# A change to a kernel

A Trainium2 kernel in raw Bass. Each change is traced through the code before it is run; then its result is given, and at the end why.

## The inputs

From the reference program:

~~~python
kernel_name = 'mk_xattn_ffn_d2_seqx_r4_d2b562'
~~~

The reference program's inputs, by name, type and shape:

~~~text
x: float32 [16, 128, 256]
ctx_1024: float32 [16, 128, 256]
L0_xattn_Wq: float32 [256, 256]
L0_xattn_Wk: float32 [256, 256]
L0_xattn_Wv: float32 [256, 256]
L0_xattn_Wo: float32 [256, 256]
L0_ffn_ln1_g: float32 [256]
L0_ffn_ln1_b: float32 [256]
L0_ffn_w1: float32 [1024, 256]
L0_ffn_b1: float32 [1024]
L0_ffn_ln2_g: float32 [1024]
L0_ffn_ln2_b: float32 [1024]
L0_ffn_w2: float32 [256, 1024]
L0_ffn_b2: float32 [256]
L1_xattn_ifgate_w: float32 [16, 768]
L1_xattn_ifgate_b: float32 [16]
L1_xattn_outnorm_w: float32 [256]
L1_ffn_weight: float32 [256, 256]
L1_ffn_gate_w: float32 [8, 256]
L1_ffn_lora_U: float32 [8, 16, 256]
L1_ffn_lora_V: float32 [8, 256, 16]
~~~

## The kernel

This version passes the check below. Parts that the changes do not touch are left out, as marked.

~~~python
from contextlib import ExitStack
import concourse.bass as bass
from concourse import mybir
F32 = mybir.dt.float32
BF16 = mybir.dt.bfloat16
ALU = mybir.AluOpType
ACT = mybir.ActivationFunctionType
AX_X = mybir.AxisListType.X
NB, S, D = 16, 128, 256
KC = D // 128
H0, DH0 = 16, 16
H1, DH1 = 8, 32
F = 1024
FC = F // 128
E, R = 8, 16
ER = E * R
NM = D + ER + E
EPS = 1e-5
MAGIC = 12582912.0
PARTS = 3
STACK = 6 * DH0
LOADED = 7 * 16
STORED = 2 * 16
GP = 2
NG = NB // GP
class Turn:
    def __init__(self, b, slot, used, first):
        self.b, self.slot, self.used, self.first = b, slot, used, first
def pipeline(eng, n, unroll, stages, turn, head=4):
    def fixed(t):
        if t < 0 or t >= n:
            return None
        return Turn(t, t % unroll, t // unroll, t)
    for t in range(head):
        turn(*[fixed(t - s) for s in range(stages)])
    with eng.Fori(head // unroll, n // unroll, 1) as j:
        for u in range(unroll):
            at = []
            for s in range(stages):
                back = u - s
                at.append(Turn(j * unroll + back, back % unroll, j + back // unroll, head))
            turn(*at)
    for t in range(n, n + stages - 1):
        turn(*[fixed(t - s) for s in range(stages)])
def done(eng, sem, at, count, per=1, extra=0):
    if isinstance(at.b, int) and per * (at.b + count) + extra <= 0:
        return
    eng.wait_ge(sem, (at.b + count) * per + extra)
class Chain:
    def __init__(self, eng, sem, per):
        self.eng, self.sem, self.per = eng, sem, per
    def start(self, at):
        self.base, self.n = at.b * self.per, 0
    def mark(self, ins):
        self.n += 1
        ins.then_inc(self.sem, 1)
        return self.base + self.n
    def link(self, ins):
        self.eng.wait_ge(self.sem, self.mark(ins))
    def end(self):
        assert self.n == self.per, (self.n, self.per)
def build(nc, A):
    ctx = ExitStack()
    with ctx:
        def sb(name, shape, dt=F32):
            return ctx.enter_context(nc.sbuf_tensor(name, shape, dt))
        def sem(name):
            return ctx.enter_context(nc.semaphore(name))
        scr_q = nc.dram_tensor("scr_q", [NG, PARTS, GP, 128, KC * S], BF16, kind="Internal").ap()
        scr_k = nc.dram_tensor("scr_k", [NG, PARTS, GP, 128, KC * S], BF16, kind="Internal").ap()
        X = sb("X", [128, NB, D])
        CTXT = sb("CTXT", [128, KC, NB * S])
        QT = sb("QT", [128, KC, NB * S])
# ... lines 74 to 76 left out
        w1f = sb("w1f", [128, KC, F]); w2f = sb("w2f", [128, FC, D])
        w1q = sb("w1q", [128, KC, F], BF16); w2q = sb("w2q", [128, FC, D], BF16)
        wg = sb("wg", [128, 2 * KC + KC, 2 * H1])
        wd = sb("wd", [128, KC, NM]); wlv = sb("wlv", [ER, D])
        rows = sb("rows", [128, 4 * D + 2 * H1 + 3 * F])
        ln1g, ln1b, b2r, gain = [rows[:, i * D:(i + 1) * D] for i in range(4)]
        ln2g, ln2b, b1r = [rows[:, 4 * D + i * F:4 * D + (i + 1) * F] for i in range(3)]
        gbias = rows[:, 4 * D + 3 * F:]
        identf = sb("identf", [128, 128]); identb = sb("identb", [128, 128], BF16)
        upper = sb("upper", [128, 128]); maskb = sb("maskb", [128, 128], BF16)
        onesf = sb("onesf", [128, 128]); mhalf = sb("mhalf", [128, H1])
        sel = sb("sel", [128, PARTS, NB, 4, H1], BF16)
        rowsel = sb("rowsel", [128, 4 * H1], BF16)
        wabs = sb("wabs", [128, 2]); wmean = sb("wmean", [128, 2])
        wscale = sb("wscale", [128, 2])
        spare = sb("spare", [128, 2])
        st = [sb(f"st{i}", [128, 12]) for i in range(2)]
        mv = [sb(f"mv{i}", [128, GP, 2]) for i in range(2)]
        ve = [sb(f"ve{i}", [128, GP]) for i in range(2)]
        rs = [sb(f"rs{i}", [128, GP]) for i in range(2)]
        lnb = [sb(f"lnb{i}", [128, GP, D]) for i in range(2)]
        lnT = [sb(f"lnT{i}", [128, KC, GP * S]) for i in range(2)]
        qpart = [sb(f"qpart{i}", [128, PARTS, GP, KC * S], BF16) for i in range(2)]
        kpart = [sb(f"kpart{i}", [128, PARTS, GP, KC * S], BF16) for i in range(2)]
        rest = [sb(f"rest{i}", [128, KC * GP * S]) for i in range(2)]
        qst = [sb(f"qst{i}", [128, H0, S], BF16) for i in range(2)]
        kst = [sb(f"kst{i}", [128, H0, S], BF16) for i in range(2)]
        cTb = [sb(f"cTb{i}", [128, KC, S]) for i in range(2)]
        vx = [sb(f"vx{i}", [128, H0, 32]) for i in range(2)]
        pT = sb("pT", [128, 4, 512])
        negm = sb("negm", [128, H0], BF16)
        negmT = [sb(f"negmT{i}", [H0, S], BF16) for i in range(2)]
        yT = sb("yT", [128, 512]); rl = sb("rl", [128, H0])
        yb = sb("yb", [128, D]); yT2 = sb("yT2", [128, KC, S])
        PS = ctx.enter_context(nc.psum_tensor("PS", [128, 8, 512], F32))
        s_wqk = sem("qk_weights_loaded"); s_w = sem("weights_loaded")
        s_const = sem("constants_ready"); s_cc = sem("constants_chain")
        s_wq = sem("ternary_chain")
        s_wsum = sem("weight_sums_ready"); s_wtot = sem("weight_totals_ready")
        s_tern = sem("ternary_ready")
        p_x = [sem(f"p_x_loaded{i}") for i in range(4)]
        p_st = sem("p_stats_chain"); p_ve = sem("p_variance_ready"); p_rs = sem("p_rstd_ready")
        p_ln = sem("p_ln_ready"); p_tr = sem("p_ln_transposed"); p_lnT = sem("p_lnT_ready")
        p_q = sem("p_q_projected"); p_k = sem("p_k_projected"); p_hi = sem("p_hi_ready")
        p_sp = sem("p_split_chain"); p_parts = sem("p_parts_ready")
        p_stored = [sem(f"p_parts_stored{i}") for i in range(2)]
        a_ld = [sem(f"a_stacks_loaded{i}") for i in range(2)]
        a_row = [sem(f"a_shift_row_written{i}") for i in range(2)]
# ... lines 125 to 131 left out
        x_v = A["x"].rearrange("b t d -> t b d")
        def chunks(w):
            return w.rearrange("(c p) n -> p c n", p=128)
        hb = [pT[:, 2 * i:2 * i + 2, :].rearrange("p a n -> p (a n)") for i in range(2)]
        gl = [qst[i][:].rearrange("p h t -> p (h t)").bitcast(F32) for i in range(2)]
        n2 = [kst[i][:].rearrange("p h t -> p (h t)").bitcast(F32) for i in range(2)]
        flat2 = w2f[:].rearrange("p c n -> p (c n)")
        u2 = flat2[:, 0:F]
        h2T = sb("h2T", [128, FC, S], BF16)
        junk = sb("junk", [128, F], BF16)
        t1 = sb("t1", [128, D]); h1 = sb("h1", [128, D]); u1 = sb("u1", [128, D])
        hT = sb("hT", [128, KC, S], BF16)
# ... lines 144 to 150 left out
        PRET = w1f[:].rearrange("p c n -> p (c n)")[0:2 * H1, :]
# ... lines 152 to 168 left out
        part = [sb(f"gpart{i}", [128, PARTS, S], BF16) for i in range(2)]
        APARTS = sb("APARTS", [128, 4, S], BF16); MPARTS = sb("MPARTS", [128, 4, S], BF16)
# ... lines 171 to 196 left out
        d_gT = sem("d_gatedT_ready"); d_l = sem("d_lora_done"); d_o = sem("d_out_ready")
        d_st = [sem(f"d_stored{i}") for i in range(2)]
        block = ctx.enter_context(nc.Block())
        @block.sync
        def _(sp):
            def load_group(g):
                if g >= 4:
                    sp.wait_ge(p_ln, g - 3)
                    sp.wait_ge(p_k, g - 3)
                rows_g, cols_g = slice(g * GP, (g + 1) * GP), slice(g * GP * S, (g + 1) * GP * S)
                sp.dma_start(X[:, rows_g, :], x_v[:, rows_g, :]).then_inc(p_x[g % 4], 16)
                sp.dma_start(CTXT[:, :, cols_g], ctxT_v[:, :, cols_g]).then_inc(p_x[g % 4], 16)
            def load_weights():
                for t, name in ((wvo, "wvo"), (w1f, "w1T"), (w2f, "w2T"), (wg, "wg"), (wd, "wd")):
                    sp.dma_start(t[:], chunks(A[name])).then_inc(s_w, 16)
                sp.dma_start(wlv[:], A["loraV"]).then_inc(s_w, 16)
                sp.dma_start(rows[:], A["rows"].partition_broadcast(128)).then_inc(s_w, 16)
            def store_parts(g):
                sp.wait_ge(p_parts, g + 1)
                for buf, scr in ((qpart, scr_q), (kpart, scr_k)):
                    sp.dma_start(scr[g].rearrange("n j p x -> p (n j) x"),
                                 buf[g % 2][:].rearrange("p n j x -> p (n j) x")).then_inc(p_stored[g % 2], 16)
            load_group(0)
            sp.dma_start(wqk[:], chunks(A["wqk"])).then_inc(s_wqk, 16)
            for g in range(1, 4):
                load_group(g)
            for g in range(NG):
                if g + 4 < NG:
                    load_group(g + 4)
                if g == NG - 5:
                    load_weights()
                store_parts(g)
            def load_stacks(at):
                done(sp, a_s2, at, -1, 4)
                done(sp, a_vm, at, -1)
                s = a_ld[at.slot]
                if isinstance(at.b, int):
                    g = at.b // GP
                    sp.wait_ge(p_stored[g % 2], (g // 2 + 1) * STORED)
                q, k = qst[at.slot], kst[at.slot]
                qd, kd = [scr[at.used, :, at.slot].rearrange("n (i h) x -> n i (h x)", i=DH0) for scr in (scr_q, scr_k)]
                for dst, src in ((q[0:48], qd[0:1].to_broadcast([3, DH0, H0 * S])), (k[0:48], kd),
                                 (q[48:80], qd[1:2].to_broadcast([2, DH0, H0 * S])), (k[48:80], kd[0:2]),
                                 (q[80:96], qd[2]), (k[80:96], kd[0])):
                    sp.dma_start(dst.rearrange("p h t -> p (h t)"), src).then_inc(s, 16)
                sp.dma_start(cTb[at.slot][:], ctxT_v[:, :, bass.ds(at.b * S, S)]).then_inc(s, 16)
            def write_shift_row(at):
                sp.wait_ge(a_n, at.b + 1)
                sp.dma_start(qst[at.slot][STACK:STACK + 1], negmT[at.slot][:]).then_inc(a_row[at.slot], 16)
            def turn_a(f, b):
                if f:
                    if not isinstance(f.b, int) and f.slot == 0:
                        for i in range(2):
                            sp.wait_ge(p_stored[i], NG // 2 * STORED)
                    load_stacks(f)
                if b:
                    write_shift_row(b)
            pipeline(sp, NB, 2, 2, turn_a)
            sp.wait_ge(c_z, 1)
            def load_c(at):
                done(sp, c_s, at, -1, 2)
                done(sp, c_pv, at, -1)
                s = c_ld[at.slot % 2]
                for h in range(4):
                    sp.dma_start(kBD[at.slot % 2][32 * h:32 * h + 32, h],
                                 ctxT_v[32 * h:32 * h + 32, :, bass.ds(at.b * S, S)]).then_inc(s, 16)
                sp.dma_start(vx2[at.slot % 2][:, :, 0:DH1],
                             A["ctx"][at.b].rearrange("t (h e) -> t h e", h=H1)).then_inc(s, 16)
            def store_out(at):
                sp.wait_ge(d_o, at.b + 1)
                sp.dma_start(A["out"][at.b], outb[at.slot % 2]).then_inc(d_st[at.slot % 2], 16)
            def turn_cd(a, _b, _c, _d, stored):
                if a:
                    load_c(a)
                if stored:
                    store_out(stored)
            pipeline(sp, NB, 4, 5, turn_cd)
            for i in range(2):
                sp.wait_ge(d_st[i], 16 * NB // 2)
        @block.gpsimd
        def _(pool):
            n = [0]
            def step(ins):
                n[0] += 1
                ins.then_inc(s_cc, 1)
                pool.wait_ge(s_cc, n[0])
            gp = nc.gpsimd
            step(gp.memset(mhalf[:], -0.5))
            for i in range(2):
                step(gp.memset(kst[i][STACK:STACK + 1], 1.0))
                step(gp.memset(vx[i][:, :, DH0:32], 0.0))
                step(gp.memset(vx[i][:, :, DH0:DH0 + 1], 1.0))
            step(gp.memset(sel[:], 0.0))
            step(gp.memset(identf[:], 0.0))
            step(gp.memset(onesf[:], 1.0))
            step(gp.affine_select(out=identf[:], in_=identf[:], compare_op=ALU.not_equal, fill=1.0, base=0,
                                  pattern=[[-1, 128]], channel_multiplier=1))
            step(gp.affine_select(out=upper[:], in_=onesf[:], compare_op=ALU.is_ge, fill=0.0, base=0,
                                  pattern=[[1, 128]], channel_multiplier=-1))
            step(gp.memset(maskb[:], 0.0))
            step(gp.affine_select(out=maskb[:], in_=maskb[:], compare_op=ALU.is_ge, fill=-30000.0, base=0,
                                  pattern=[[1, 128]], channel_multiplier=-1))
            step(gp.tensor_copy(identb[:], identf[:]))
            for k in range(PARTS):
                step(gp.tensor_copy(sel[:, k, :, k, :], identf[:].rearrange("p (b h) -> p b h", b=NB)))
            step(gp.memset(rowsel[:], 0.0))
            for k in range(4):
                v = rowsel[:].rearrange("p (b h) -> p b h", b=4)
                step(gp.affine_select(out=v, in_=v, compare_op=ALU.not_equal, fill=1.0, base=-8 * k,
                                      pattern=[[-32, 4], [-1, H1]], channel_multiplier=1))
            gp.memset(junk[:, 0:2], 0.0).then_inc(s_const, 1)
            for i in range(2):
                step(gp.memset(vx2[i][:, :, DH1:64], 1.0))
                step(gp.memset(kBD[i][:], 0.0))
            gp.memset(junk[:, 0:2], 0.0).then_inc(c_z, 1)
            def turn_p(f, _ln, _b):
                if f:
                    pool.wait_ge(p_ve, f.b + 1)
                    done(pool, p_ln, f, -1)
                    gp.tensor_tensor(rs[f.slot % 2][:], ve[f.slot % 2][:], mhalf[:, 0:GP], ALU.pow).then_inc(p_rs, 1)
            pipeline(pool, NG, 4, 3, turn_p)
            pool.wait_ge(s_w, 16 * 7)
            pool.wait_ge(a_x, NB)
            def turn_b(n, a, b, c, d, e, f):
                if c:
                    pool.wait_ge(b_g2, c.b + 1)
                    gp.tensor_tensor(n2[c.slot], n2[c.slot], ln2b, ALU.add).then_inc(b_h2, 1)
                if n:
                    pool.wait_ge(b_w1, n.b + 1)
                    gp.tensor_tensor(sm1[n.slot][:, 3:4], sm1[n.slot][:, 2:3], mhalf[:, 0:1], ALU.pow).then_inc(b_r1, 1)
                if b:
                    z = sm2[b.slot]
                    pool.wait_ge(b_w2, b.b + 1)
                    gp.tensor_tensor(z[:, 3:4], z[:, 2:3], mhalf[:, 0:1], ALU.pow).then_inc(b_r2, 1)
                    pool.wait_ge(b_r2, b.b + 1)
                    gp.tensor_tensor(z[:, 4:5], z[:, 0:1], z[:, 3:4], ALU.mult).then_inc(b_nb, 1)
                if c:
                    pool.wait_ge(b_u1, c.b + 1)
                    gp.tensor_tensor(X[:, c.b, :], X[:, c.b, :], b2r, ALU.add).then_inc(b_xb, 1)
                if b:
                    pool.wait_ge(b_n2, b.b + 1)
                    gp.tensor_tensor(n2[b.slot], n2[b.slot], ln2g, ALU.mult).then_inc(b_g2, 1)
                if d:
                    pool.wait_ge(b_w3, d.b + 1)
                    gp.tensor_tensor(sm4[d.slot][:, 3:4], sm4[d.slot][:, 2:3], mhalf[:, 0:1], ALU.pow).then_inc(b_r3, 1)
            pipeline(pool, NB, 2, 7, turn_b, head=6)
            def turn_cd(a, b, c, d):
                if c:
                    pool.wait_ge(d_w, c.b + 1)
                    gp.tensor_tensor(smd[:, 3:4], smd[:, 2:3], mhalf[:, 0:1], ALU.pow).then_inc(d_r, 1)
                if b:
                    pool.wait_ge(c_y, b.b + 1)
                    done(pool, c_x, b, 0)
                    gp.tensor_tensor(hd[:].rearrange("p (h e) -> p h e", h=H1), yc[:, :, 0:DH1],
                                     gain.rearrange("p (h e) -> p h e", h=H1), ALU.mult).then_inc(c_yg, 1)
                    pool.wait_ge(c_ms, b.b + 1)
                    gp.tensor_tensor(rr[:], ms[:], mhalf[:], ALU.pow).then_inc(c_rr, 1)
            pipeline(pool, NB, 4, 4, turn_cd)
        @block.vector
        def _(dve):
            v = nc.vector
            def take_wait(i=0):
                v.memset(spare[:, i:i + 1], 0.0)
            c1 = Chain(dve, p_st, 2)
            c2 = Chain(dve, p_sp, 4)
            def turn_p(f, a, b):
                if a:
                    dve.wait_ge(p_rs, a.b + 1)
                    done(dve, p_tr, a, -1)
                    for i in range(GP):
                        last = v.tensor_scalar(lnb[a.slot % 2][:, i, :], X[:, a.b * GP + i, :], mv[a.slot % 2][:, i, 0:1],
                                               rs[a.slot % 2][:, i:i + 1], ALU.subtract, ALU.mult)
                    last.then_inc(p_ln, 1)
                if f:
                    dve.wait_ge(p_x[f.slot], 32 * (f.used + 1))
                    c1.start(f)
                    v.bn_stats(st[f.slot % 2][:, 0:6], X[:, f.b * GP, :])
                    c1.link(v.bn_stats(st[f.slot % 2][:, 6:12], X[:, f.b * GP + 1, :]))
                    take_wait()
                    v.bn_aggr(mv[f.slot % 2][:, 0, :], st[f.slot % 2][:, 0:6])
                    c1.link(v.bn_aggr(mv[f.slot % 2][:, 1, :], st[f.slot % 2][:, 6:12]))
                    done(dve, p_rs, f, -1)
                    v.tensor_scalar(ve[f.slot % 2][:], mv[f.slot % 2][:, :, 1], EPS, None, ALU.add).then_inc(p_ve, 1)
                    c1.end()
                if b:
                    c2.start(b)
                    for n, (bank, buf) in enumerate(((2, qpart), (4, kpart))):
                        t = buf[b.slot % 2]
                        flat = [t[:, i].rearrange("p j (c t) -> p j c t", c=KC) for i in range(PARTS)]
                        ps = PS[:, bank + b.slot % 2, :].rearrange("p (c j t) -> p j c t", c=KC, j=GP)
                        r4 = rest[n][:].rearrange("p (j c t) -> p j c t", j=GP, c=KC)
                        dve.wait_ge(p_hi, b.b * 2 + n + 1)
                        c2.link(v.tensor_tensor(r4, ps, flat[0], ALU.subtract))
                        c2.link(v.tensor_copy(flat[1], r4))
                        last = v.tensor_tensor(flat[2], r4, flat[1], ALU.subtract)
                    last.then_inc(p_parts, 1)
                    c2.end()
            pipeline(dve, NG, 4, 3, turn_p)
            k = [0]
            def wlink(ins):
                k[0] += 1
                ins.then_inc(s_wq, 1)
                dve.wait_ge(s_wq, k[0])
            def ternary():
                dve.wait_ge(s_w, 16 * 7)
                dve.wait_ge(s_wtot, 1)
                w1v = w1f[:].rearrange("p c n -> p (c n)"); w2v = w2f[:].rearrange("p c n -> p (c n)")
                wlink(v.tensor_scalar(wmean[:], PS[:, 7, 0:2], 1.0 / (D * F), 1e-5, ALU.mult, ALU.max))
                wlink(v.reciprocal(wscale[:], wmean[:]))
                for i, (w, q) in enumerate(((w1v, w1q[:].rearrange("p c n -> p (c n)")),
                                            (w2v, w2q[:].rearrange("p c n -> p (c n)")))):
                    wlink(v.tensor_scalar(w, w, wscale[:, i:i + 1], MAGIC, ALU.mult, ALU.add))
                    wlink(v.tensor_scalar(w, w, MAGIC, -1.0, ALU.subtract, ALU.max))
                    last = v.tensor_scalar(q, w, 1.0, None, ALU.min)
                last.then_inc(s_tern, 1)
                wlink(v.tensor_scalar(gain, gain, 1.0, None, ALU.add))
                wlink(v.tensor_tensor(wg[:, KC:2 * KC, :], wg[:, KC:2 * KC, :], wg[:, 2 * KC:3 * KC, :], ALU.add))
            def turn_a(f, b, c):
                if c:
                    y4 = PS[:, 6, :].rearrange("p (h e) -> p h e", h=H0)
                    dve.wait_ge(a_t4, c.b + 1)
                    v.reciprocal(rl[:], y4[:, :, DH0]).then_inc(a_rl, 1)
                    dve.wait_ge(a_rl, c.b + 1)
                    done(dve, a_t2, c, 0)
                    v.tensor_tensor(yb[:].rearrange("p (h e) -> p h e", h=H0), y4[:, :, 0:DH0],
                                    rl[:].unsqueeze(2).to_broadcast([128, H0, DH0]), ALU.mult).then_inc(a_y, 1)
                if f:
                    done(dve, a_nt, f, 0)
                    for hg in range(4):
                        dve.wait_ge(a_s1, f.b * 4 + hg + 1)
                        v.tensor_reduce(negm[:, 4 * hg:4 * hg + 4], PS[:, 2 + hg % 2, :].rearrange("p (h k) -> p h k", h=4),
                                        AX_X, ALU.max, negate=True).then_inc(a_mx, 1)
                    dve.wait_ge(a_nt, f.b + 1)
                    if not (isinstance(f.b, int) and f.used == 0):
                        dve.wait_ge(a_row[f.slot], f.used * 16)
                    v.tensor_copy(negmT[f.slot][:], PS[0:H0, 6, 0:64].bitcast(BF16)).then_inc(a_n, 1)
                if c:
                    dve.wait_ge(a_o, c.b + 1)
                    v.tensor_tensor(X[:, c.b, :], PS[:, 7, 256:512], X[:, c.b, :], ALU.add).then_inc(a_x, 1)
                if f and isinstance(f.b, int) and f.b == 1:
                    ternary()
            pipeline(dve, NB, 2, 3, turn_a)
            dve.wait_ge(a_x, NB)
            q1 = Chain(dve, b_c1, 3)
            q2 = Chain(dve, b_c2, 4)
            q3 = Chain(dve, b_c3, 2)
            q4 = Chain(dve, b_c4, 2)
            def turn_b(n, a, b, c, d, e, f):
                if b:
                    zb = sm2[b.slot]
                    dve.wait_ge(b_m1, b.b + 1)
                    done(dve, b_gl, b, -1)
                    v.scalar_tensor_tensor(out=hb[b.slot], in0=PS[:, 0:2, :].rearrange("p a n -> p (a n)"),
                                           scalar=sm1[b.slot][:, 7:8], in1=b1r, op0=ALU.mult, op1=ALU.add).then_inc(b_hb, 1)
                if a:
# ... lines 452 to 455 left out
                    q2.link(v.scalar_tensor_tensor(out=h1[:], in0=t1[:], scalar=za[:, 3:4], in1=ln1b,
                                                   op0=ALU.mult, op1=ALU.add))
                    q2.link(v.tensor_reduce(za[:, 4:5], h1[:], AX_X, ALU.max, apply_absolute_value=True))
                    q2.link(v.tensor_scalar(za[:, 5:6], za[:, 4:5], 1e-5, 1.0 / 127.0, ALU.max, ALU.mult))
                    a4 = q2.mark(v.reciprocal(za[:, 6:7], za[:, 5:6]))
                    v.tensor_scalar(za[:, 7:8], za[:, 5:6], wmean[:, 0:1], None, ALU.mult)
                    dve.wait_ge(b_c2, a4)
                    done(dve, b_t1, a, 0)
# ... lines 464 to 526 left out
            def link(ins):
                gn[0] += 1
                ins.then_inc(g, 1)
                dve.wait_ge(g, gn[0])
# ... lines 531 to 566 left out
            def turn_cd(a, b, c, d):
                def weights(n):
                    dve.wait_ge(c_d, a.b * 2 + n + 1)
                    dve.wait_ge(c_s, a.b * 2 + n + 1)
                    if n == 0:
                        done(dve, c_pv, a, 0)
                    v.scalar_tensor_tensor(out=smT[n], in0=PS[:, 2 + n, :], scalar=SC1, in1=dT[n],
                                           op0=ALU.mult, op1=ALU.mult).then_inc(c_sm, 1)
                if d:
                    dve.wait_ge(d_m, d.b + 1)
                    v.tensor_reduce(ngm[:], PS[:, 7, D + ER:NM], AX_X, ALU.max, negate=True).then_inc(d_mx, 1)
                    k2.start(d)
                    dve.wait_ge(d_e, d.b + 1)
# ... lines 580 to 615 left out
                if b:
                    cc.start(b)
                    dve.wait_ge(c_y, b.b + 1)
                    cc.link(v.scalar_tensor_tensor(out=den[:, :, 0], in0=yc[:, :, DH1], scalar=-1.0, in1=EM[:, b.b, :],
                                                   op0=ALU.mult, op1=ALU.max))
                    cc.link(v.tensor_tensor(den[:, :, 1], den[:, :, 0], yc[:, :, DH1], ALU.max))
                    cc.link(v.tensor_scalar(den[:, :, 0], den[:, :, 1], 5e-5, None, ALU.add))
                    cc.mark(v.reciprocal(den[:, :, 1], den[:, :, 0]))
# ... lines 624 to 628 left out
                    cc.end()
            pipeline(dve, NB, 4, 4, turn_cd)
        @block.scalar
        def _(act):
            s = nc.scalar
            def turn_p(_st, f, b):
                if b:
                    if not (isinstance(b.b, int) and b.b < 2):
                        act.wait_ge(p_stored[b.slot % 2], (b.used * 2 + b.slot // 2) * STORED)
                    act.wait_ge(p_q, b.b + 1)
                    s.activation(qpart[b.slot % 2][:, 0].rearrange("p j (c t) -> p j c t", c=KC),
                                 PS[:, 2 + b.slot % 2, :].rearrange("p (c j t) -> p j c t", c=KC, j=GP), ACT.Copy).then_inc(p_hi, 1)
                    act.wait_ge(p_k, b.b + 1)
                    s.activation(kpart[b.slot % 2][:, 0].rearrange("p j (c t) -> p j c t", c=KC),
                                 PS[:, 4 + b.slot % 2, :].rearrange("p (c j t) -> p j c t", c=KC, j=GP), ACT.Copy).then_inc(p_hi, 1)
                if f:
                    act.wait_ge(p_tr, f.b + 1)
                    done(act, p_q, f, -1)
                    s.activation(lnT[f.slot % 2][:].rearrange("p c t -> p (c t)"), PS[:, f.slot % 2, :], ACT.Copy).then_inc(p_lnT, 1)
            pipeline(act, NG, 4, 3, turn_p)
            act.wait_ge(s_w, 16 * 7)
            for i, (w, q) in enumerate(((w1f, w1q), (w2f, w2q))):
                last = s.activation(q[:].rearrange("p c n -> p (c n)"), w[:].rearrange("p c n -> p (c n)"), ACT.Abs,
                                    accum_out=wabs[:, i:i + 1])
            last.then_inc(s_wsum, 1)
            act.wait_ge(s_const, 1)
            def turn_a(f, b, c):
                def exp(hg):
                    act.wait_ge(a_s2, b.b * 4 + hg + 1)
                    done(act, a_pv, b, -1, 4, hg + 1)
                    s.activation(pT[:, hg, :], PS[:, hg % 2, :], ACT.Exp, scale=float(DH0) ** -0.5).then_inc(a_e, 1)
                if b:
                    exp(0)
                    exp(1)
                if c:
                    act.wait_ge(a_t2, c.b + 1)
                    done(act, a_o, c, 0)
                    s.activation(yT2[:].rearrange("p c t -> p (c t)"), PS[:, 7, 0:256], ACT.Copy).then_inc(a_yT2, 1)
                if b:
                    exp(2)
                    exp(3)
                    act.wait_ge(a_pv, b.b * 4 + 4)
                    done(act, a_t4, b, 0)
                    s.activation(yT[:], PS[:, 5, :], ACT.Copy).then_inc(a_yT, 1)
                if f:
                    act.wait_ge(a_vm, f.b + 1)
                    done(act, a_pv, f, -1, 4)
                    s.activation(vx[f.slot][:, :, 0:DH0], PS[:, 4, 0:256].rearrange("p (h e) -> p h e", h=H0),
                                 ACT.Copy).then_inc(a_v, 1)
            pipeline(act, NB, 2, 3, turn_a)
            def turn_b(_n, a, b, c, d, e, f):
                if d:
                    act.wait_ge(b_t8, d.b + 1)
                    done(act, b_m2, d, 0)
                    s.activation(h2T[:].rearrange("p c t -> p (c t)"), PS[:, 5:7, :].rearrange("p a n -> p (a n)"),
                                 ACT.Copy, bias=-MAGIC).then_inc(b_h2T, 1)
                if b:
                    act.wait_ge(b_hb, b.b + 1)
                    done(act, b_n2, b, -1)
                    s.activation(gl[b.slot], hb[b.slot], ACT.Gelu, accum_out=gsum[b.slot][:]).then_inc(b_gl, 1)
                    act.wait_ge(b_nm, b.b + 1)
                    done(act, b_w2, b, -1)
                    s.activation(junk[:], gl[b.slot], ACT.Square, bias=sm2[b.slot][:, 0:1],
                                 accum_out=gssq[b.slot][:]).then_inc(b_sq, 1)
                if a:
                    act.wait_ge(b_t1, a.b + 1)
                    done(act, b_m1, a, 0)
                    s.activation(hT[:].rearrange("p c t -> p (c t)"), PS[:, 4, 0:256], ACT.Copy, bias=-MAGIC).then_inc(b_hT, 1)
                if e:
                    act.wait_ge(b_t3, e.b + 1)
                    s.activation(QT[:, :, bass.ds(e.b * S, S)], PS[:, 7, 0:256].rearrange("p (c t) -> p c t", c=KC),
                                 ACT.Copy).then_inc(b_QT, 1)
                if b:
                    act.wait_ge(b_nb, b.b + 1)
                    done(act, b_u2, b, -1)
                    s.activation(n2[b.slot], gl[b.slot], ACT.Identity, scale=sm2[b.slot][:, 3:4],
                                 bias=sm2[b.slot][:, 4:5]).then_inc(b_n2, 1)
                if c:
                    act.wait_ge(b_s3, c.b + 1)
                    done(act, b_t8, c, 0)
                    s.activation(u2, n2[c.slot], ACT.Copy, scale=sm3[c.slot][:, 3:4], bias=MAGIC).then_inc(b_u2, 1)
# ... lines 710 to 718 left out
            def turn_cd(a, b, c, d):
                def exp(n):
                    act.wait_ge(c_arg, a.b * 2 + n + 1)
                    done(act, c_sm, a, -1, 2, n + 1)
                    s.activation(dT[n], PS[:, n, :], ACT.Exp).then_inc(c_d, 1)
                if d:
                    act.wait_ge(d_mx, d.b + 1)
                    s.activation(eD[:], PS[:, 7, D + ER:NM], ACT.Exp, bias=ngm[:], accum_out=esum[:]).then_inc(d_e, 1)
                if b:
                    act.wait_ge(c_pv, b.b + 1)
# ... lines 729 to 750 left out
        def _(pe):
            t = nc.tensor
            pe.wait_ge(s_const, 1)
            pe.wait_ge(s_wqk, 16)
            def turn_p(_st, f, b):
                if b:
                    pe.wait_ge(p_lnT, b.b + 1)
                    done(pe, p_parts, b, -1)
                    for w, rhs, bank, s_out in ((wq, lnT[b.slot % 2], 2, p_q), (wk, None, 4, p_k)):
                        if rhs is None:
                            pe.wait_ge(p_x[b.slot], 32 * (b.used + 1))
                        for oc in range(KC):
                            for kc in range(KC):
                                mov = rhs[:, kc, :] if rhs is not None else CTXT[:, kc, bass.ds(b.b * GP * S, GP * S)]
                                last = t.matmul(PS[:, bank + b.slot % 2, oc * 256:(oc + 1) * 256],
                                                w[:, kc, oc * 128:(oc + 1) * 128], mov,
                                                start=(kc == 0), stop=(kc == KC - 1))
                        last.then_inc(s_out, 1)
                if f:
                    pe.wait_ge(p_ln, f.b + 1)
                    done(pe, p_lnT, f, -1)
                    for i in range(GP):
                        for c in range(KC):
                            last = t.transpose(PS[:, f.slot % 2, c * 256 + i * S:c * 256 + (i + 1) * S],
                                               lnb[f.slot % 2][:, i, c * 128:(c + 1) * 128], identf[:])
                    last.then_inc(p_tr, 1)
            pipeline(pe, NG, 4, 3, turn_p)
            pe.wait_ge(p_parts, NG)
            pe.wait_ge(s_wsum, 1)
            t.matmul(PS[:, 7, 0:2], onesf[:], wabs[:], start=True, stop=True).then_inc(s_wtot, 1)
            def turn_a(f, b, c):
                def shifted(hg):
                    done(pe, a_e, b, 0, 4, hg - 1)
                    for j in range(4):
                        h = 4 * hg + j
                        last = t.matmul(PS[:, hg % 2, j * 128:(j + 1) * 128], kst[b.slot][0:STACK + 1, h, :],
                                        qst[b.slot][0:STACK + 1, h, :], start=True, stop=True)
                    last.then_inc(a_s2, 1)
                def for_max(hg):
                    done(pe, a_mx, f, 0, 4, hg - 1)
                    for j in range(4):
                        h = 4 * hg + j
                        last = t.matmul(PS[:, 2 + hg % 2, j * 128:(j + 1) * 128], qst[f.slot][0:STACK, h, :],
                                        kst[f.slot][0:STACK, h, :], start=True, stop=True)
                    last.then_inc(a_s1, 1)
                def pv(hg):
                    pe.wait_ge(a_e, b.b * 4 + hg + 1)
                    if hg == 0:
                        pe.wait_ge(a_v, b.b + 1)
                        done(pe, a_yT, b, 0)
                    for j in range(4):
                        h = 4 * hg + j
                        last = t.matmul(PS[32 * j:32 * j + 32, 5, hg * 128:(hg + 1) * 128], vx[b.slot][:, h, :],
                                        pT[:, hg, j * 128:(j + 1) * 128], start=True, stop=True)
                    last.then_inc(a_pv, 1)
                if c:
                    pe.wait_ge(a_yT, c.b + 1)
                    done(pe, a_n, c, 2) if f else pe.wait_ge(a_n, NB)
                    for i in range(4):
                        last = t.transpose(PS[:, 6, i * 128:(i + 1) * 128], yT[:, i * 128:(i + 1) * 128], identf[:])
                    last.then_inc(a_t4, 1)
                if b:
                    pe.wait_ge(a_row[b.slot], 16 * (b.used + 1))
                    shifted(0)
                if f:
                    pe.wait_ge(a_ld[f.slot], LOADED * (f.used + 1))
                    for_max(0)
                if b:
                    shifted(1)
                if f:
                    for_max(1)
                if b:
                    pv(0)
                if c:
                    pe.wait_ge(a_y, c.b + 1)
                    done(pe, a_x, c, 0)
                    pe.wait_ge(s_wq, 1)
                    for i in range(KC):
                        last = t.transpose(PS[:, 7, i * 128:(i + 1) * 128], yb[:, i * 128:(i + 1) * 128], identf[:])
                    last.then_inc(a_t2, 1)
                if f:
                    for_max(2)
                if b:
                    shifted(2)
                    pv(1)
                if c:
                    pe.wait_ge(a_yT2, c.b + 1)
                    for kc in range(KC):
                        last = t.matmul(PS[:, 7, 256:512], yT2[:, kc, :], wo[:, kc, :],
# ... lines 840 to 846 left out
                if f:
                    pe.wait_ge(a_mx, f.b * 4 + 4)
                    done(pe, a_y, f, -1)
                    t.transpose(PS[0:H0, 6, 0:64].bitcast(BF16), negm[:], identb[:]).then_inc(a_nt, 1)
                if b:
                    pv(3)
# ... lines 853 to 861 left out
            def turn_b(_n, a, b, c, d, e, f):
                if d:
                    pe.wait_ge(b_u2, d.b + 1)
                    done(pe, b_h2T, d, 0)
                    for i in range(FC):
                        last = t.transpose(PS[:, 5 + i // 4, (i % 4) * 128:(i % 4 + 1) * 128],
                                           u2[:, i * 128:(i + 1) * 128], identf[:])
                    last.then_inc(b_t8, 1)
                    pe.wait_ge(b_h2T, d.b + 1)
                    done(pe, b_x, d, 0)
                    for i in range(FC):
                        last = t.matmul(PS[:, 2, 0:256], h2T[:, i, :], w2q[:, i, :], start=(i == 0), stop=(i == FC - 1))
                    last.then_inc(b_m2, 1)
                if a:
                    pe.wait_ge(b_u1, a.b + 1)
                    done(pe, b_hT, a, 0)
                    for i in range(KC):
                        last = t.transpose(PS[:, 4, i * 128:(i + 1) * 128], u1[:, i * 128:(i + 1) * 128], identf[:])
                    last.then_inc(b_t1, 1)
                if e:
                    pe.wait_ge(b_n3, e.b + 1)
                    done(pe, b_QT, e, 0)
                    for i in range(KC):
                        last = t.transpose(PS[:, 7, i * 128:(i + 1) * 128], n3[:, i * 128:(i + 1) * 128], identf[:])
                    last.then_inc(b_t3, 1)
                if a:
                    pe.wait_ge(b_hT, a.b + 1)
                    done(pe, b_hb, a, 0)
                    for n in range(2):
                        for kc in range(KC):
                            last = t.matmul(PS[:, n, :], hT[:, kc, :], w1q[:, kc, n * 512:(n + 1) * 512],
                                            start=(kc == 0), stop=(kc == KC - 1))
                    last.then_inc(b_m1, 1)
                if e:
                    pe.wait_ge(b_QT, e.b + 1)
                    done(pe, b_PRE, e, 0)
                    for i in range(2 * KC):
                        src = QT if i < KC else CTXT
                        last = t.matmul(PS[0:2 * H1, 3, 0:S], wg[:, i, :], src[:, i % KC, bass.ds(e.b * S, S)],
                                        start=(i == 0), stop=(i == 2 * KC - 1))
                    last.then_inc(b_pre, 1)
# ... lines 903 to 910 left out
            t.matmul(PS[:, 1, 0:128], spf, upper[:], start=False, stop=True)
            t.matmul(PS[:, 1, 256:384], upper[:], spf, start=True, stop=True).then_inc(g_pe, 1)
            pe.wait_ge(g, 7)
            t.transpose(PS[:, 1, 128:256], MT[:], identf[:]).then_inc(g_tp, 1)
            pe.wait_ge(g_pre, 3)
            for n in range(2):
# ... lines 917 to 923 left out
            def turn_cd(a, b, c, d):
                def log_d(n):
                    done(pe, c_d, a, 0, 2, n - 1)
                    hs = a.slot * H1 + 4 * n
                    bank = PS[:, n, :]
                    t.matmul(bank, identb[:], maskb[:].unsqueeze(1).to_broadcast([128, 4, 128]), start=True, stop=False)
                    for j in range(4):
                        t.matmul(bank[:, j * 128:(j + 1) * 128], rowsel[:, hs + j:hs + j + 1].to_broadcast([128, 128]),
                                 MPARTS[:, a.used, :], start=False, stop=False, skip_group_check=True)
                    t.matmul(bank, APARTS[:, a.used, :], rowsel[:, hs:hs + 4].unsqueeze(2).to_broadcast([128, 4, 128]),
                             start=False, stop=True).then_inc(c_arg, 1)
                def scores(n):
                    if n == 0:
                        pe.wait_ge(c_ld[a.slot % 2], 80 * (a.used * 2 + a.slot // 2 + 1))
                    else:
                        done(pe, d_gT, a, -2)
                    done(pe, c_sm, a, 0, 2, n - 1)
                    for j in range(4):
                        last = t.matmul(PS[:, 2 + n, j * 128:(j + 1) * 128], kBD[a.slot % 2][:, j, n, :],
                                        QT[:, n, bass.ds(a.b * S, S)], start=True, stop=True)
                    last.then_inc(c_s, 1)
# ... lines 945 to 947 left out
                if d:
                    pe.wait_ge(d_g, d.b + 1)
                    t.transpose(PS[:, 3, 0:128], gt[:], identf[:]).then_inc(d_gt, 1)
                if a:
                    log_d(1)
                if d:
                    pe.wait_ge(d_gT, d.b + 1)
                    t.matmul(PS[:, 7, 0:D], gtT[:], wlv[:], start=False, stop=True, skip_group_check=True).then_inc(d_l, 1)
                if a:
                    scores(1)
# ... lines 958 to 984 left out
def kernel(**inputs):
# ... lines 986 to 989 left out
    def t2(w):
        return np.ascontiguousarray(w.T)
    def by_dim(w):
        return w.reshape(D, 2, 8, DH0).transpose(0, 1, 3, 2).reshape(D, D)
# ... lines 994 to 1008 left out
    aps = {k: nc.dram_tensor("in_" + k, v.shape, mybir.dt.from_np(v.dtype), kind="ExternalInput").ap() for k, v in arrays.items()}
    aps["out"] = nc.dram_tensor("out", [NB, S, D], F32, kind="ExternalOutput").ap()
# ... lines 1011 to 1013 left out
~~~

## The check

Each version is built for the chip and then run in the instruction-level simulator with its race detector on. The run must end, and the outputs must be finite and agree with the reference within bounds. A version can fail by a data race, a semaphore race, a deadlock, NaN or inf, wrong values, a read of memory that it has not written, or a refusal by the build. The simulator fills memory that was never written with NaN and refuses most reads of bytes that still belong to an earlier tile.

## Change 1, to the kernel above

~~~diff
--- before.py
+++ after.py
@@ -109,7 +109,8 @@
         yT = sb("yT", [128, 512]); rl = sb("rl", [128, H0])
         yb = sb("yb", [128, D]); yT2 = sb("yT2", [128, KC, S])
         PS = ctx.enter_context(nc.psum_tensor("PS", [128, 8, 512], F32))
-        s_wqk = sem("qk_weights_loaded"); s_w = sem("weights_loaded")
+        s_wqk = sem("qk_weights_loaded"); s_w = sem("other_weights_loaded")
+        s_wvo = sem("vo_weights_loaded"); s_w12 = sem("ffn_weights_loaded")
         s_const = sem("constants_ready"); s_cc = sem("constants_chain")
         s_wq = sem("ternary_chain")
         s_wsum = sem("weight_sums_ready"); s_wtot = sem("weight_totals_ready")
@@ -206,11 +207,16 @@
                 rows_g, cols_g = slice(g * GP, (g + 1) * GP), slice(g * GP * S, (g + 1) * GP * S)
                 sp.dma_start(X[:, rows_g, :], x_v[:, rows_g, :]).then_inc(p_x[g % 4], 16)
                 sp.dma_start(CTXT[:, :, cols_g], ctxT_v[:, :, cols_g]).then_inc(p_x[g % 4], 16)
-            def load_weights():
-                for t, name in ((wvo, "wvo"), (w1f, "w1T"), (w2f, "w2T"), (wg, "wg"), (wd, "wd")):
-                    sp.dma_start(t[:], chunks(A[name])).then_inc(s_w, 16)
-                sp.dma_start(wlv[:], A["loraV"]).then_inc(s_w, 16)
-                sp.dma_start(rows[:], A["rows"].partition_broadcast(128)).then_inc(s_w, 16)
+            def load_weights(part):
+                if part == 0:
+                    sp.dma_start(w1f[:], chunks(A["w1T"])).then_inc(s_w12, 16)
+                    sp.dma_start(w2f[:], chunks(A["w2T"])).then_inc(s_w12, 16)
+                elif part == 1:
+                    sp.dma_start(rows[:], A["rows"].partition_broadcast(128)).then_inc(s_w, 16)
+                    sp.dma_start(wg[:], chunks(A["wg"])).then_inc(s_w, 16)
+                else:
+                    sp.dma_start(wd[:], chunks(A["wd"])).then_inc(s_w, 16)
+                    sp.dma_start(wlv[:], A["loraV"]).then_inc(s_w, 16)
             def store_parts(g):
                 sp.wait_ge(p_parts, g + 1)
                 for buf, scr in ((qpart, scr_q), (kpart, scr_k)):
@@ -224,7 +230,7 @@
                 if g + 4 < NG:
                     load_group(g + 4)
                 if g == NG - 5:
-                    load_weights()
+                    sp.dma_start(wvo[:], chunks(A["wvo"])).then_inc(s_wvo, 16)
                 store_parts(g)
             def load_stacks(at):
                 done(sp, a_s2, at, -1, 4)
@@ -251,6 +257,8 @@
                     load_stacks(f)
                 if b:
                     write_shift_row(b)
+                if f and isinstance(f.b, int) and f.b in (1, 2, 3):
+                    load_weights(f.b - 1)
             pipeline(sp, NB, 2, 2, turn_a)
             sp.wait_ge(c_z, 1)
             def load_c(at):
@@ -282,21 +290,32 @@
                 pool.wait_ge(s_cc, n[0])
             gp = nc.gpsimd
             step(gp.memset(mhalf[:], -0.5))
+            step(gp.memset(identf[:], 0.0))
+            step(gp.affine_select(out=identf[:], in_=identf[:], compare_op=ALU.not_equal, fill=1.0, base=0,
+                                  pattern=[[-1, 128]], channel_multiplier=1))
+            gp.memset(junk[:, 0:2], 0.0).then_inc(s_const, 1)
+            pool.wait_ge(s_const, 1)
+            def turn_p(f, _ln, _b):
+                if f:
+                    pool.wait_ge(p_ve, f.b + 1)
+                    done(pool, p_ln, f, -1)
+                    gp.tensor_tensor(rs[f.slot % 2][:], ve[f.slot % 2][:], mhalf[:, 0:GP], ALU.pow).then_inc(p_rs, 1)
+            pipeline(pool, NG, 4, 3, turn_p)
+            pool.wait_ge(p_rs, NG)
             for i in range(2):
                 step(gp.memset(kst[i][STACK:STACK + 1], 1.0))
                 step(gp.memset(vx[i][:, :, DH0:32], 0.0))
                 step(gp.memset(vx[i][:, :, DH0:DH0 + 1], 1.0))
-            step(gp.memset(sel[:], 0.0))
-            step(gp.memset(identf[:], 0.0))
             step(gp.memset(onesf[:], 1.0))
-            step(gp.affine_select(out=identf[:], in_=identf[:], compare_op=ALU.not_equal, fill=1.0, base=0,
-                                  pattern=[[-1, 128]], channel_multiplier=1))
+            step(gp.tensor_copy(identb[:], identf[:]))
+            gp.memset(junk[:, 0:2], 0.0).then_inc(s_const, 1)
+            pool.wait_ge(s_const, 2)
             step(gp.affine_select(out=upper[:], in_=onesf[:], compare_op=ALU.is_ge, fill=0.0, base=0,
                                   pattern=[[1, 128]], channel_multiplier=-1))
             step(gp.memset(maskb[:], 0.0))
             step(gp.affine_select(out=maskb[:], in_=maskb[:], compare_op=ALU.is_ge, fill=-30000.0, base=0,
                                   pattern=[[1, 128]], channel_multiplier=-1))
-            step(gp.tensor_copy(identb[:], identf[:]))
+            step(gp.memset(sel[:], 0.0))
             for k in range(PARTS):
                 step(gp.tensor_copy(sel[:, k, :, k, :], identf[:].rearrange("p (b h) -> p b h", b=NB)))
             step(gp.memset(rowsel[:], 0.0))
@@ -304,18 +323,11 @@
                 v = rowsel[:].rearrange("p (b h) -> p b h", b=4)
                 step(gp.affine_select(out=v, in_=v, compare_op=ALU.not_equal, fill=1.0, base=-8 * k,
                                       pattern=[[-32, 4], [-1, H1]], channel_multiplier=1))
-            gp.memset(junk[:, 0:2], 0.0).then_inc(s_const, 1)
             for i in range(2):
                 step(gp.memset(vx2[i][:, :, DH1:64], 1.0))
                 step(gp.memset(kBD[i][:], 0.0))
             gp.memset(junk[:, 0:2], 0.0).then_inc(c_z, 1)
-            def turn_p(f, _ln, _b):
-                if f:
-                    pool.wait_ge(p_ve, f.b + 1)
-                    done(pool, p_ln, f, -1)
-                    gp.tensor_tensor(rs[f.slot % 2][:], ve[f.slot % 2][:], mhalf[:, 0:GP], ALU.pow).then_inc(p_rs, 1)
-            pipeline(pool, NG, 4, 3, turn_p)
-            pool.wait_ge(s_w, 16 * 7)
+            pool.wait_ge(s_w, 16 * 4)
             pool.wait_ge(a_x, NB)
             def turn_b(n, a, b, c, d, e, f):
                 if c:
@@ -397,11 +409,12 @@
                 k[0] += 1
                 ins.then_inc(s_wq, 1)
                 dve.wait_ge(s_wq, k[0])
+            def weight_means():
+                dve.wait_ge(s_wtot, 1)
+                wlink(v.tensor_scalar(wmean[:], PS[:, 7, 0:2], 1.0 / (D * F), 1e-5, ALU.mult, ALU.max))
             def ternary():
-                dve.wait_ge(s_w, 16 * 7)
-                dve.wait_ge(s_wtot, 1)
+                dve.wait_ge(s_w, 16 * 4)
                 w1v = w1f[:].rearrange("p c n -> p (c n)"); w2v = w2f[:].rearrange("p c n -> p (c n)")
-                wlink(v.tensor_scalar(wmean[:], PS[:, 7, 0:2], 1.0 / (D * F), 1e-5, ALU.mult, ALU.max))
                 wlink(v.reciprocal(wscale[:], wmean[:]))
                 for i, (w, q) in enumerate(((w1v, w1q[:].rearrange("p c n -> p (c n)")),
                                             (w2v, w2q[:].rearrange("p c n -> p (c n)")))):
@@ -420,6 +433,8 @@
                     done(dve, a_t2, c, 0)
                     v.tensor_tensor(yb[:].rearrange("p (h e) -> p h e", h=H0), y4[:, :, 0:DH0],
                                     rl[:].unsqueeze(2).to_broadcast([128, H0, DH0]), ALU.mult).then_inc(a_y, 1)
+                    if isinstance(c.b, int) and c.b == 1:
+                        weight_means()
                 if f:
                     done(dve, a_nt, f, 0)
                     for hg in range(4):
@@ -433,7 +448,7 @@
                 if c:
                     dve.wait_ge(a_o, c.b + 1)
                     v.tensor_tensor(X[:, c.b, :], PS[:, 7, 256:512], X[:, c.b, :], ALU.add).then_inc(a_x, 1)
-                if f and isinstance(f.b, int) and f.b == 1:
+                if f and isinstance(f.b, int) and f.b == 3:
                     ternary()
             pipeline(dve, NB, 2, 3, turn_a)
             dve.wait_ge(a_x, NB)
@@ -646,12 +661,13 @@
                     done(act, p_q, f, -1)
                     s.activation(lnT[f.slot % 2][:].rearrange("p c t -> p (c t)"), PS[:, f.slot % 2, :], ACT.Copy).then_inc(p_lnT, 1)
             pipeline(act, NG, 4, 3, turn_p)
-            act.wait_ge(s_w, 16 * 7)
-            for i, (w, q) in enumerate(((w1f, w1q), (w2f, w2q))):
-                last = s.activation(q[:].rearrange("p c n -> p (c n)"), w[:].rearrange("p c n -> p (c n)"), ACT.Abs,
-                                    accum_out=wabs[:, i:i + 1])
-            last.then_inc(s_wsum, 1)
-            act.wait_ge(s_const, 1)
+            def weight_sums():
+                act.wait_ge(s_w12, 16 * 2)
+                for i, (w, q) in enumerate(((w1f, w1q), (w2f, w2q))):
+                    last = s.activation(q[:].rearrange("p c n -> p (c n)"), w[:].rearrange("p c n -> p (c n)"), ACT.Abs,
+                                        accum_out=wabs[:, i:i + 1])
+                last.then_inc(s_wsum, 1)
+            act.wait_ge(s_const, 2)
             def turn_a(f, b, c):
                 def exp(hg):
                     act.wait_ge(a_s2, b.b * 4 + hg + 1)
@@ -675,6 +691,8 @@
                     done(act, a_pv, f, -1, 4)
                     s.activation(vx[f.slot][:, :, 0:DH0], PS[:, 4, 0:256].rearrange("p (h e) -> p h e", h=H0),
                                  ACT.Copy).then_inc(a_v, 1)
+                    if isinstance(f.b, int) and f.b == 2:
+                        weight_sums()
             pipeline(act, NB, 2, 3, turn_a)
             def turn_b(_n, a, b, c, d, e, f):
                 if d:
@@ -776,8 +794,8 @@
                     last.then_inc(p_tr, 1)
             pipeline(pe, NG, 4, 3, turn_p)
             pe.wait_ge(p_parts, NG)
-            pe.wait_ge(s_wsum, 1)
-            t.matmul(PS[:, 7, 0:2], onesf[:], wabs[:], start=True, stop=True).then_inc(s_wtot, 1)
+            pe.wait_ge(s_const, 2)
+            pe.wait_ge(s_wvo, 16)
             def turn_a(f, b, c):
                 def shifted(hg):
                     done(pe, a_e, b, 0, 4, hg - 1)
@@ -824,7 +842,10 @@
                 if c:
                     pe.wait_ge(a_y, c.b + 1)
                     done(pe, a_x, c, 0)
-                    pe.wait_ge(s_wq, 1)
+                    if isinstance(c.b, int) and c.b == 1:
+                        pe.wait_ge(s_wsum, 1)
+                        t.matmul(PS[:, 7, 0:2], onesf[:], wabs[:], start=True, stop=True).then_inc(s_wtot, 1)
+                        pe.wait_ge(s_wq, 1)
                     for i in range(KC):
                         last = t.transpose(PS[:, 7, i * 128:(i + 1) * 128], yb[:, i * 128:(i + 1) * 128], identf[:])
                     last.then_inc(a_t2, 1)
~~~

### Trace

1. The hunks in order.
   - Semaphores: `s_w` is renamed, and `s_wvo` and `s_w12` are added.
   - SP: `load_weights(part)` sends w1f/w2f to `s_w12`. It sends rows/wg, then wd/wlv, to `s_w`.
   - SP: at g == 3 only wvo is loaded, on `s_wvo`. The other parts go out in `turn_a` at f.b = 1, 2, 3.
   - Pool: mhalf and identf come first, then a `s_const` increment, the whole p pipeline and `wait_ge(p_rs, NG)`. The kst row, vx, onesf and identb follow, with a second `s_const` increment. Then come upper, maskb, sel, rowsel, vx2, kBD and `c_z`. The `s_w` count becomes 64.
   - DVE: `weight_means` is split off at c.b == 1, and `ternary` moves from f.b == 1 to f.b == 3.
   - ACT: `weight_sums` moves to the end of f.b == 2, and the `s_const` wait becomes 2.
   - PE: it waits for `s_const` 2 and `s_wvo` 16 before `turn_a`. The bank 7 totals matmul moves to c.b == 1.

2. Semaphore counts. `s_w12` gets w1f and w2f, 32, and ACT waits for `16 * 2`. `s_w` gets rows, wg, wd and wlv, 64, and Pool and DVE wait for `16 * 4`. `s_wvo` gets 16 and PE waits for 16. Every wait asks for the full total, so no partial DMA count can meet one. Two more semaphores are a small growth.

3. Do the integer tests fire exactly once? With head = 4, turns 0 to 3 use integers, so f.b = 1, 2, 3 occur at t = 1, 2, 3 and c.b = 1 at t = 3. Loop turns give register expressions, which `isinstance(..., int)` rejects. The tail has c.b = 14 and 15. Each piece therefore runs once.

4. Does PE get identf before the first transpose? Pool steps the memset and the affine_select through `s_cc`, and only then issues the memset carrying `s_const`. PE waits for 1. In `turn_p` PE reads identf, lnb, weights, lnT and CTXT; only identf comes from Pool. The pow reads `mhalf`, stepped first. The printed p stages read no other constant.

5. Constants for phase a. The kst row 96, vx columns 16 to 31, onesf and identb are all stepped before the second `s_const`. PE reads them in `shifted`, `pv`, the totals matmul and the negm transpose, after `pe.wait_ge(s_const, 2)`. SP writes kst rows 0 to 95, disjoint from row 96. ACT writes vx columns 0 to 15, also disjoint, after waiting for 2. The two `s_const` increments come from Pool in order, and Pool itself waits for 1 before going on, so the wait for 1 can be met only by the first or something later. No ambiguity here.

6. Who orders upper, maskb, sel and rowsel, which no longer precede any `s_const` increment? Their printed readers on PE are the gate part and `log_d`, both after `turn_b`; the reader of sel is left out. Pool steps every one of these before it enters `turn_b`. DVE cannot normalise block 0 without Pool's `b_r1`, and PE's `turn_b` opens stage a with `pe.wait_ge(b_u1, a.b + 1)`. The chain is Pool constants, `b_r1`, DVE `b_u1`, PE. That covers the readers after it. kBD and vx2 keep `sp.wait_ge(c_z, 1)` before `load_c`.

7. junk is written three times by Pool: the first is waited by `pool.wait_ge(s_const, 1)`, the second by 2. The third is followed by Pool's `b_r1` work. ACT's Square writes junk only after `b_hb`, which rests on sm1 results derived from `b_r1`. Each Q7 core takes its instructions in order and completion needs all eight, so a completed `b_r1` implies the memset is done.

8. Removed waits on PE. The old `s_wsum` wait before `turn_a` also implied all weights were loaded. wvo now has its own wait. The w1q/w2q readers come in `turn_b`; the lines between the phases (853 to 861) are left out. wg is read under stage e after `b_n3` from DVE, which passed `dve.wait_ge(s_w, 64)` and the wg addition in `ternary`. wlv is read in the last phase, behind the same DVE order. rows is read by DVE and Pool after their own waits. Does phase a start on busy banks without the old wait? PE has waited for `p_lnT` up to NG, so ACT's reads of banks 0 and 1 are done. `pe.wait_ge(p_parts, NG)` covers banks 2 to 5.

9. Turn 3 as a possible deadlock (f = 3, b = 2, c = 1).
   - DVE: `a_t4` >= 2, rl, `a_t2` >= 1, yb with `a_y` = 2, then `wait_ge(s_wtot, 1)`.
   - PE must reach the totals matmul without DVE's turn 3 maxima. c needs `a_yT` 2 and `a_n` >= 3, both from turn 2. shifted(0) needs `a_row[0]` 32. for_max(0) needs `a_mx` >= 11, and for_max(1) needs 12; turn 2 leaves 12. shifted(1) needs `a_e` >= 8, and turn 2 gives 8. pv(0) needs `a_e` 9, `a_v` 3 and `a_yT` >= 2.
   - ACT gives `a_v` 3 in turn 2 before `weight_sums`, then exp(0) of turn 3 gives 9 with `a_pv` >= 5.
   - PE then has `a_y` 2, `a_x` >= 1 from turn 2, and `s_wsum`. It issues the matmul; DVE does the means, `s_wq` = 1; PE goes on. for_max(2), which needs `a_mx` 13, comes after that. No cycle among these three.

10. Does SP deliver in time? Turn 1: load_stacks(1), shift row 0 on `a_n` 1, then w1f/w2f. ACT waits for these at the end of its turn 2, which SP does not need for turn 1. Turn 2: stacks need `a_s2` >= 4 and the shift row `a_n` 2; then rows/wg. Turn 3: `a_s2` >= 8, `a_vm` >= 2, `a_n` 3, all from engines' turns up to 2; then wd/wlv. DVE's `ternary` wait for 64 at the end of turn 3 therefore depends on nothing DVE has yet to produce. It closes.

11. Bank 7 around the new matmul. Turn 2 used columns 0:256, read by ACT, and `pe.wait_ge(a_yT2, c.b + 1)` followed. DVE's read of 256:512 is closed by `done(pe, a_x, c, 0)`, 1. The matmul has start and stop, so it clears bits with no open group printed there. DVE reads 0:2 after `s_wtot`; PE's transposes wait on `s_wq` 1, raised by that very read. No two engines meet in the bank.

12. w1f, w1q and wmean. ACT reads w1f after `s_w12` 32 and writes |w| into w1q. DVE's `ternary` no longer waits for w1f directly, but `weight_means` earlier on DVE waited for `s_wtot`, behind `s_wsum`, behind ACT's `s_w12` wait. So both the overwrite of w1f and of w1q are ordered. The reciprocal reads wmean after the `wlink` wait. The sums are of unmodified weights, so values hold. Apart from `weight_sums` and `ternary`, phase a does not read rows or w1f in the printed lines.

13. Weighing. No fault is found. The riskiest new access is the totals matmul into bank 7 in the middle of turn 3, closed by `done(pe, a_x, c, 0)` before and `pe.wait_ge(s_wq, 1)` after. The residual doubt is a hidden reader of sel or another late constant, or a hidden alias. The forecast is that this version passes.

Verdict before the run: it passes the check (chance of passing: 88 in 100).

### Result

The version passed the check.

## Why change 1 passed

A near version failed with a data race:

~~~text
RaceCondition: Serialization hazard (Pool instruction with Q7 core 6 writing SBUF partitions 96-111 then Pool instruction with Q7 core 0 writing SBUF partitions 96-111): the earlier instruction is Pool instruction #17 and engine Pool is only synchronized with Pool instructions through #16 when the current instruction issues; two Q7 cores both reading, or both writing, the same 16 SBUF partitions at the same time can corrupt data and hang the Pool engine (seen on trn2 hardware). Make the Pool engine wait for the earlier instruction's completion before it issues the current one.
Earlier instruction:
[cut]
~~~

From that version to this one:

~~~diff
--- before.py
+++ after.py
@@ -302,4 +302,5 @@
                     gp.tensor_tensor(rs[f.slot % 2][:], ve[f.slot % 2][:], mhalf[:, 0:GP], ALU.pow).then_inc(p_rs, 1)
             pipeline(pool, NG, 4, 3, turn_p)
+            pool.wait_ge(p_rs, NG)
             for i in range(2):
                 step(gp.memset(kst[i][STACK:STACK + 1], 1.0))
~~~

The change moves all the Pool constants except `mhalf` and `identf` behind the group pipeline. The riskiest seam is the last `ALU.pow` into `rs`, followed by `gp.memset(kst[i][STACK:STACK + 1], 1.0)`. STACK is 6 * 16 = 96.

The pow's output starts at partition 0, so core 6 serves 96-111. The memset's operand starts at 96, where the cores are counted from that start, so core 0 writes there. The message states the deciding rule: two Q7 cores must not both read, or both write, the same 16 partitions at once. It names partitions, not tensors, and here the two tensors differ. The Trainium skill's GPSIMD page supplies the mechanism: consecutive Pool instructions are no barrier between cores.

`pool.wait_ge(p_rs, NG)` keeps it right. The pow increments `p_rs` once per group and NG is 8, so the wait is met only when the eighth pow is complete. Inside the pipeline no Pool wait on `p_rs` exists. The near version lacks only this line, and its message names core 6, then core 0, on 96-111, with Pool synchronized through #16 and not #17. The added wait counts only pows, so the earlier instruction is the last pow. The later one is the first kst memset, the next Pool instruction in the code.

In the kernel before the change, the memset of kst followed `step(gp.memset(mhalf[:], -0.5))`, and `step` waits on `s_cc`. Here each kst memset is itself stepped before the next Pool instruction. The kernel was not run on a chip.

The trace in hindsight. The forecast was right, but the real seam was never tested: step 1 listed `wait_ge(p_rs, NG)` and no later step asked what it orders. Steps 9 to 11 carried the verdict, on the schedule around turn 3 and bank 7. Step 6 rested partly on the unseen reader of sel, and step 8 on the lines between the phases. The pass settles, for the simulator, the doubts about a late constant and a hidden alias.

To carry over. When Pool work is moved so that an instruction on operands starting at partition 0 comes just before one starting at another partition, check that Pool waits for the earlier one's completion, even if the two touch different tensors.
